# A change to a kernel

A Trainium2 kernel in raw Bass. Each change is traced through the code before it is run; then its result is given, and at the end why.

## The inputs

From the reference program:

~~~python
kernel_name = 'mk_conv_preact_d4_conv_nchw64_r2_3c5e35'
~~~

The reference program's inputs, by name, type and shape:

~~~text
x: float32 [4, 32, 32, 32]
L0_conv_W1: float32 [288, 32]
L0_conv_W2: float32 [2592, 32]
L0_conv_bias_w: float32 [32, 1, 1]
L1_conv_weight: float32 [32, 32, 3, 3]
L1_conv_bias: float32 [32]
L2_conv_W_in: float32 [32, 32]
L2_conv_b_in: float32 [32]
L2_conv_Wq: float32 [4, 32, 32, 3, 3]
L2_conv_Wk: float32 [4, 32, 32, 3, 3]
L2_conv_Wv: float32 [4, 32, 32, 3, 3]
L2_conv_Wproj: float32 [4, 4, 32, 32]
L2_conv_b_gates: float32 [4, 32]
L2_conv_W_out: float32 [32, 32]
L2_conv_b_out: float32 [32]
L3_conv_weights1: float32 [32, 32, 32, 32]
~~~

## The kernel

This version passes the check below. Parts that the changes do not touch are left out, as marked.

~~~python
from contextlib import ExitStack
import numpy as np
import concourse.bass as bass
from concourse import mybir
F32 = mybir.dt.float32
BF16 = mybir.dt.bfloat16
I32 = mybir.dt.int32
F32R = mybir.dt.float32r
ACT = mybir.ActivationFunctionType
ALU = mybir.AluOpType
AX = mybir.AxisListType
P = 128
B, C, H, W = 4, 32, 32, 32
HW = H * W
HALF = HW // 2
WP = W + 2
NP = WP * WP
# ... lines 18 to 20 left out
MAPS = [LINEAR, (0, 0), (0, 1), (1, 0), (1, 1), (1, -1), (2, 0), (0, 2), (1, 2), (1, -2), (2, 1), (2, -1), (2, 2), (2, -2)]
N_MAPS = len(MAPS)
PLANE = 386
# ... lines 24 to 37 left out
HEADS, HC = 4, 8
G = B * HEADS
KH = H - 2
KEYS = KH * KH
KHALF = KEYS // 2
DT = KEYS // P
KREST = KEYS - DT * P
KDIFF = KEYS
KW = KEYS + KHALF
# ... lines 47 to 52 stand in the diff
GATES = (0, 2, 3)
SCORE_RING = (0, 1, 2)
MAX_RING = (3, 4, 5)
O_RING = (6, 7)
XIN_BANKS = (0, 1, 2, 6, 3, 4, 5, 7)
PIECES = (slice(0, HALF), slice(HALF, HALF + HALF // 2), slice(HALF + HALF // 2, HW))
GATE_BANKS = ((3, 4, 5), (3, 4, 5), (0, 1, 2))
OUT_BANKS = (4, 7, 6)
# ... lines 61 to 71 stand in the diff
def attention_plan():
    stream, i = [], 0
    def put(kind, *rest):
# ... lines 75 to 93 stand in the diff
        n = min(MOVED, len(stream) - 1 - at)
        moved = stream[at + 1:at + 1 + n] + [stream[at]]
        numbers = sorted(item[1] for item in moved)
        stream[at:at + 1 + n] = [(item[0], k, *item[2:]) for item, k in zip(moved, numbers)]
    plan = []
    def take(n):
        while n > 0 and stream:
            item = stream.pop(0)
            plan.append(item)
            if item[0] != "split":
# ... lines 104 to 127 stand in the diff
                if prev[0] == 2 * B - 2:
                    later += [(step + 1, ("gates", 0)), (step + 2, ("cell", 0)), (step + 3, ("hidden", 0)),
                              (step + 4, ("out", 0))]
            plan += [item for at, item in later if at <= step]
            later = [(at, item) for at, item in later if at > step]
            prev = (s, t)
# ... lines 134 to 140 left out
CONSTS = {}
def _place(names):
    at = 0
    for name, n in names:
        CONSTS[name] = (at, n)
        at += n
    return at
N_FIRST = _place([("l0w", len(PAIRS) * 32), ("l0bias", 1)])
# ... lines 149 to 156 stand in the diff
def build(nc, x, consts, wmodes, out):
    ctx = ExitStack()
    with ctx:
        def sb(name, shape, dt=F32):
            return ctx.enter_context(nc.sbuf_tensor(name, shape, dt))
        def sem(name):
            return ctx.enter_context(nc.semaphore(name))
        xa = sb("xa", [P, HW])
# ... lines 165 to 175 stand in the diff
        vrest = sb("vrest", [P, B, P])
        ot = sb("ot", [P, 2, HALF])
        on = sb("on", [P, 2, HALF])
# ... lines 179 to 194 stand in the diff
            return cst[r0:r1, at:at + n]
# ... lines 196 to 205 stand in the diff
        l0t = arena_b[:, 8192 + B * HW:8192 + (B + 1) * HW]
        xst = arena_b[:, 0:B * H * WP].rearrange("p (b n) -> p b n", b=B)
        at = B * H * WP
        vs = arena_b[:, at:at + KEYS]
        at += KEYS
        k_first = arena_b[:, at:at + KHALF]
        k_diff = arena_b[:, at + KHALF:at + 2 * KHALF]
        assert at + 2 * KHALF <= 8192
        kparts = over(base_b, "kparts", 8192, [PARTS, KW + 2])
# ... lines 215 to 221 stand in the diff
        y1 = arena_b[:, 0:4 * HW]
        z1 = arena_b[:, 4 * HW:6 * HW]
# ... lines 224 to 229 stand in the diff
        wm_loaded = sem("wm_loaded")
        dve_step = sem("dve_step")
        padded = sem("padded")
        zeros_ready = sem("zeros_ready")
# ... lines 234 to 238 left out
        l0_half = sem("l0_half")
# ... lines 240 to 256 left out
        k_high = sem("k_high")
        k_low = sem("k_low")
        kd_ready = sem("kd_ready")
        q_high = sem("q_high")
        q_low = sem("q_low")
# ... lines 262 to 272 left out
        fixed_ready = sem("fixed_ready")
        rest_zeroed = sem("rest_zeroed")
        rest_ready = sem("rest_ready")
        mcols_zeroed = sem("mcols_zeroed")
        rep_act = sem("rep_act")
        rep_dve = sem("rep_dve")
        max_scored = sem("max_scored")
        max_read = sem("max_read")
# ... lines 281 to 286 stand in the diff
        o_read = sem("o_read")
        o_summed = sem("o_summed")
        o_scaled = sem("o_scaled")
        attn_ready = sem("attn_ready")
# ... lines 291 to 318 left out
        def window(image, py, px, y0, ny, nx):
            rows = image[:, (y0 + py) * WP:(y0 + py + ny) * WP].rearrange("p (y x) -> p y x", x=WP)
            return rows[:, :, px:px + nx]
        plan = attention_plan()
        def block_bank(i):
            return MAX_RING[i % len(MAX_RING)]
        blocks_read = {}
# ... lines 326 to 344 stand in the diff
                    act_copies += 1
                    blocks_read[item[1]] = (rep_act, act_copies)
# ... lines 347 to 354 stand in the diff
        def first_of_pair(i):
            return i + 1
        def mode_part(engine, k2, lh, g, part):
            rows = slice(32 * g, 32 * g + 32)
            half = slice(lh * MODES, (lh + 1) * MODES)
# ... lines 360 to 369 left out
        @block.sync
        def _(sp):
            for e in range(2):
                half = slice(e * HALF, (e + 1) * HALF)
# ... lines 374 to 379 stand in the diff
                half = slice(e * HALF, (e + 1) * HALF)
                sp.wait_ge(res_ready, e + 1)
                sp.dma_start(out[:, half], xb[:, half]).then_inc(stored, 16)
            sp.wait_ge(stored, 2 * 16)
        @block.gpsimd
        def _(pool):
            nc.gpsimd.memset(zeros[:], 0.0).then_inc(zeros_ready, 1)
# ... lines 387 to 394 left out
                pool.wait_ge(rsqrt_done, n + 1)
            rsqrt(0)
            pool.wait_ge(padded, 1)
            nc.gpsimd.memset(xst[:], 0.0).then_inc(xst_zeroed, 1)
# ... lines 399 to 409 stand in the diff
            nc.gpsimd.memset(xst[0:32, :, 0:WP], 0.0).then_inc(xin_ready, 1)
            pool.wait_ge(xin_act, 4)
            pool.wait_ge(xin_dve, 4)
            pool.wait_ge(xin_ready, 1)
            nc.gpsimd.memset(xst[64:96, :, (H - 1) * WP:H * WP], 0.0).then_inc(xin_ready, 1)
            pool.wait_ge(vt_ready, 2 + HEADS)
            pool.wait_ge(xin_ready, 2)
            nc.gpsimd.memset(vt[:, :, :, HC:HC + 1], 1.0).then_inc(vt_zeroed, 1)
            for h in range(HEADS):
# ... lines 419 to 435 stand in the diff
                    if n >= 2:
                        pool.wait_ge(attn_ready, n - 1)
                    nc.gpsimd.tensor_tensor(on[:, n % 2, :].rearrange("p (a c) -> p a c", c=32),
                                            ot[:, n % 2, :].rearrange("p (a c) -> p a c", c=32),
                                            rden[:, n % 2, :, None].to_broadcast([P, 16, 32]),
                                            ALU.mult).then_inc(o_scaled, 1)
            pool.wait_ge(scored, 2 * B * EXP_UNITS)
            nc.gpsimd.memset(arena_a[:, 0:8192], 0.0).then_inc(xm_zeroed, 1)
# ... lines 444 to 452 left out
        def _(act):
            act.wait_ge(padded, 1)
            for n0, n1 in CUTS:
                nc.scalar.activation(maps[:, 0, n0:n1], xp[:, n0:n1], ACT.Copy).then_inc(act_map, 1)
                nc.scalar.activation(maps[:, 1, n0:n1], xp[:, n0:n1], ACT.Square, scale=VOLTERRA_SCALE ** 0.5
                                     ).then_inc(act_map, 1)
            for e in range(2):
                act.wait_ge(l0_half, e + 1)
# ... lines 461 to 467 left out
            act.wait_ge(consts_loaded, 16)
# ... lines 469 to 474 left out
            nc.scalar.activation(k_first, ps[:, 0, 0:KHALF], ACT.Copy).then_inc(k_copied, 1)
            nc.scalar.activation(kparts[:, 0, 0:KHALF], ps[:, 0, 0:KHALF], ACT.Copy).then_inc(k_high, 1)
            act.wait_ge(kd_ready, 1)
            nc.scalar.activation(kparts[:, 0, KDIFF:KW], k_diff, ACT.Copy).then_inc(k_high, 1)
            nc.scalar.activation(kparts[:, 0, KHALF:KEYS], ps[:, 1, 0:KHALF], ACT.Copy).then_inc(k_high, 1)
            act.wait_ge(q_done, 1)
            nc.scalar.activation(qparts[:, 0, 0:HALF], ps[:, 2, :], ACT.Copy).then_inc(q_high, 1)
            for item in plan:
                if item[0] == "score":
                    n = item[1]
                    act.wait_ge(scored, n + 1)
                    if n >= PRING:
                        old_half, old = divmod(n - PRING, EXP_UNITS)
                        act.wait_ge(pv_done, old_half * (DT + 1) + old // HEADS + 1)
                    nc.scalar.activation(probs[:, n % PRING, :], ps[:, SCORE_RING[n % len(SCORE_RING)], :], ACT.Exp).then_inc(expd, 1)
                elif item[0] == "max" and item[4] == "diff":
                    i = item[1]
                    d = diffs.index(i)
                    act.wait_ge(max_scored, i + 1)
                    if d >= 3:
                        act.wait_ge(*blocks_read[first_of_pair(diffs[d - 3])])
# ... lines 496 to 515 stand in the diff
                elif item[0] == "vcopy":
                    act.wait_ge(v_done, 2)
                    nc.scalar.activation(vs.rearrange("p (a n) -> p a n", a=2), ps[:, 0:2, 0:KHALF],
                                         ACT.Copy).then_inc(vs_ready, 1)
                elif item[0] == "gates":
                    p = item[1]
                    act.wait_ge(gb_ready, 2)
                    for i in range(3):
                        act.wait_ge(gate_done, 3 * p + i + 1)
                        nc.scalar.activation(tmp3[:, i, PIECES[p]], piece_bank(GATE_BANKS[p][i], p), ACT.Tanh,
                                             bias=gb[:, i:i + 1], scale=1.0 if i == 1 else 0.5).then_inc(gate_act, 1)
# ... lines 527 to 532 left out
        def _(dve):
# ... lines 534 to 543 left out
            def norm_from_stats(src, dst):
                link(nc.vector.bn_aggr(small[:, 0:2], stats[:, :].rearrange("p (a b) -> p a b", b=6)))
                mean, var, v, y, t, nh = (small[:, i:i + 1] for i in range(6))
                nc.vector.tensor_scalar(nh, var, EPS, -0.5, ALU.add, ALU.mult).then_inc(dve_step, 1)
                chain[0] += 1
                nc.vector.tensor_scalar(v, var, EPS, None, ALU.add).then_inc(var_ready, 1)
# ... lines 550 to 563 left out
            for n0, n1 in CUTS:
                for m, (dy, dx) in list(enumerate(MAPS))[2:]:
                    at = dy * WP + dx
                    nc.vector.scalar_tensor_tensor(maps[:, m, n0:n1], xp[:, n0:n1], VOLTERRA_SCALE,
                                                   xp[:, at + n0:at + n1], ALU.mult, ALU.mult).then_inc(map_ready, 1)
            for e in range(2):
                dve.wait_ge(l0_half, e + 1)
# ... lines 571 to 578 left out
            nc.vector.scalar_tensor_tensor(xb[:], l0t, c_("l0bias"), xa[:], ALU.add, ALU.add).then_inc(l0_read, 1)
# ... lines 580 to 582 left out
            dve.wait_ge(consts_loaded, 16)
            dve.wait_ge(l1s_done, 1)
            for px in range(3):
                nc.vector.tensor_tensor(
                    l1s[:, px, :].rearrange("p (b o) -> p b o", b=B),
                    ps[0:96, 7, px * 32:(px + 1) * 32].unsqueeze(1).to_broadcast([96, B, 32]),
                    c_("dmask", 0, 96).unsqueeze(2).to_broadcast([96, B, 32]), ALU.mult).then_inc(l1s_ready, 1)
            for e in range(2):
                half = slice(e * HALF, (e + 1) * HALF)
# ... lines 592 to 604 left out
            nc.vector.tensor_scalar(xb[:], xc[:], c_("bout"), None, ALU.add).then_inc(l1_read, 1)
# ... lines 606 to 615 left out
            nc.vector.tensor_tensor(k_diff, ps[:, 1, 0:KHALF], k_first, ALU.subtract).then_inc(kd_ready, 1)
            dve.wait_ge(k_high, 1)
            nc.vector.tensor_tensor(kparts[:, 1, 0:KHALF], ps[:, 0, 0:KHALF], kparts[:, 0, 0:KHALF], ALU.subtract
                                    ).then_inc(k_low, 1)
            dve.wait_ge(kd_ready, 1)
            dve.wait_ge(k_high, 2)
            nc.vector.tensor_tensor(kparts[:, 1, KDIFF:KW], k_diff, kparts[:, 0, KDIFF:KW], ALU.subtract
                                    ).then_inc(k_low, 1)
            dve.wait_ge(k_high, 3)
            nc.vector.tensor_tensor(kparts[:, 1, KHALF:KEYS], ps[:, 1, 0:KHALF], kparts[:, 0, KHALF:KEYS], ALU.subtract
                                    ).then_inc(k_low, 1)
            dve.wait_ge(q_high, 1)
            nc.vector.tensor_tensor(qparts[:, 1, 0:HALF], ps[:, 2, :], qparts[:, 0, 0:HALF], ALU.subtract
                                    ).then_inc(q_low, 1)
            def split_max(s):
                dve.wait_ge(max_read, split_after[s])
                link(nc.vector.tensor_reduce(negm[:], mx[:], AX.X, ALU.max, negate=True))
                if s > 0:
# ... lines 634 to 641 stand in the diff
            for item in plan:
                if item[0] == "max" and item[4] != "diff":
                    _, i, _, a, kind = item
                    dve.wait_ge(max_scored, i + 1)
                    bank = ps[:, block_bank(i), 0:KHALF]
                    if i - 1 in diffs:
                        d = diffs.index(i - 1)
                        dve.wait_ge(max_relu, d + 1)
                        if d >= 2:
                            dve.wait_ge(*blocks_read[first_of_pair(diffs[d - 2])])
                        nc.vector.tensor_tensor_reduce(out=sums[:, d % 2, :], in0=bank, in1=relus[:, d % 3, :],
                                                       scale=1.0, scalar=-3.0e38, op0=ALU.add, op1=ALU.max,
                                                       accum_out=mx[:, a, 0:1]).then_inc(max_read, 1)
                    else:
                        e = 0 if kind == "first" else 1
                        nc.vector.tensor_reduce(mx[:, a, e:e + 1], bank, AX.X, ALU.max).then_inc(max_read, 1)
# ... lines 658 to 670 stand in the diff
                    bank = block_bank(i)
                    if what == "mean":
                        nc.vector.tensor_scalar(win9[:, 1, :], ps[:, bank, 0:9], 1.0 / KEYS, c_("bin"), ALU.mult, ALU.add
                                                ).then_inc(max_read, 1)
                    elif what == "value":
                        nc.vector.tensor_copy(a2[:], ps[:, bank, 0:1]).then_inc(max_read, 1)
                    else:
                        nc.vector.tensor_tensor(gb[:], ps[:, bank, 0:3], c_("gbias"), ALU.add).then_inc(max_read, 1)
                        dve.wait_ge(*blocks_read[i])
# ... lines 680 to 682 left out
                elif item[0] == "qsplit":
                    dve.wait_ge(q_high, 2)
                    nc.vector.tensor_tensor(qparts[:, 1, HALF:HW], ps[:, 6, :], qparts[:, 0, HALF:HW], ALU.subtract
                                            ).then_inc(q_low, 1)
# ... lines 687 to 703 left out
                elif item[0] == "read":
                    n = item[1]
                    dve.wait_ge(pv_done, (n + 1) * (DT + 1))
# ... lines 707 to 754 left out
            for i in range(2):
                src = banks(4 + 2 * i).rearrange("p (b c k jl) -> p b k jl c", b=B, c=C, jl=2)
# ... lines 757 to 784 left out
            for e in range(2):
                half = slice(e * HALF, (e + 1) * HALF)
# ... lines 787 to 789 left out
        def _(pe):
            mm = nc.tensor.matmul
# ... lines 792 to 831 left out
            for i in range(3):
                for r in range(3):
                    at = r * WP + i * PLANE
# ... lines 835 to 865 left out
            images = [slice(32 * b, 32 * b + 32) for b in range(B)]
            v2w = c_("v2w").rearrange("p (s o) -> p s o", o=32)
            proj2 = c_("proj2").rearrange("p (s o) -> p s o", o=32)
            for e in range(2):
                pe.wait_ge(xin_ready, e + 1)
                for px in range(3):
# ... lines 872 to 896 stand in the diff
                bank = ring_bank(i)
                if what == "mean":
                    pe.wait_ge(win_ready, 6)
                    last = mm(ps[:, bank, 0:9], c_("win"), win9[:, 0, :], start=True, stop=True)
                elif what == "value":
                    pe.wait_ge(*blocks_read[windows["mean"]])
# ... lines 903 to 905 left out
                else:
                    pe.wait_ge(*blocks_read[windows["value"]])
# ... lines 908 to 910 left out
                last.then_inc(max_scored, 1)
            def turn_values(part):
                if part == 0:
                    pe.wait_ge(vs_ready, 1)
                    pe.wait_ge(q_low, 2)
                    for t in range(4):
                        last = nc.tensor.transpose(ps[:, 6, t * P:(t + 1) * P], vs[:, t * P:(t + 1) * P], c_("ident"))
                else:
                    for t in range(4, DT):
                        nc.tensor.transpose(ps[:, 7, (t - 4) * P:(t - 3) * P], vs[:, t * P:(t + 1) * P], c_("ident"))
                    for h in range(HEADS):
                        last = mm(ps[32 * h:32 * h + KREST, 7, 3 * P:4 * P], vs[:, DT * P:KEYS], c_("ident"),
                                  start=True, stop=True)
                last.then_inc(vt_done, 1)
            def max_block(i, s, a, kind):
# ... lines 926 to 961 stand in the diff
                bank = O_RING[half % len(O_RING)]
                if t == 0 and half >= len(O_RING):
                    pe.wait_ge(o_read, half - len(O_RING) + 1)
                if t < DT:
                    pe.wait_ge(expd, n0 + HEADS)
# ... lines 967 to 970 left out
                else:
                    pe.wait_ge(expd, n0 + 1)
                    last = mm(ps[:, bank, :], vrest[:, half % B, :], probs[:, n0 % PRING, :], start=False,
                              stop=True, skip_group_check=True)
# ... lines 975 to 986 stand in the diff
                elif item[0] == "window":
                    of_window(*item[1:])
                elif item[0] == "conv":
                    _, what, e, px = item
                    if what == "q":
                        conv_tap((2, 6), qkv[:, 0], H, W, 0, q_done, e, px)
                    else:
                        if (e, px) == (0, 0):
                            pe.wait_ge(k_low, 3)
                        conv_tap((0, 1), qkv[:, 2], KH, KH, 1, v_done, e, px)
                elif item[0] == "vt":
                    turn_values(item[1])
                elif item[0] == "turn":
                    turn_maxima(*item[1:])
                elif item[0] == "score":
# ... lines 1002 to 1007 stand in the diff
                elif item[0] == "gates":
                    p = item[1]
                    if p == 0:
                        for i in range(len(MAX_RING)):
                            pe.wait_ge(*blocks_read[turn_of[2 * B - 1] - i])
# ... lines 1013 to 1015 left out
                    else:
                        pe.wait_ge(expd, 2 * B * EXP_UNITS)
# ... lines 1018 to 1037 left out
            for i, m in enumerate(("mt", "mrt")):
                pe.wait_ge(t2_ready, i + 1)
                src = tmp3[:, 1 + i, :].rearrange("p (c k) -> p c k", k=MODES)
# ... lines 1041 to 1097 left out
def layout_consts(i):
    c = np.zeros((P, N_CONST), np.float32)
    def put(name, value, rows=P):
        at, n = CONSTS[name]
        c[0:rows, at:at + n] = np.asarray(value).reshape(rows, n)
# ... lines 1103 to 1105 left out
    for s, (m, py, px) in enumerate(PAIRS):
        p, q = tap_pair(MAPS[m], py, px)
        l0[:, s, :] = w1[:, p] if MAPS[m] is LINEAR else w2[:, p, q]
    put("l0w", np.tile(l0, (B, 1, 1)))
    put("l0bias", np.tile(np.asarray(i["L0_conv_bias_w"]).reshape(32), B))
# ... lines 1111 to 1119 left out
    put("l1bias", np.tile(np.asarray(i["L1_conv_bias"]), B))
    put("win", blocks(np.asarray(i["L2_conv_W_in"]).T))
    put("bin", np.tile(np.asarray(i["L2_conv_b_in"]), B))
    qkv = np.stack([np.asarray(i["L2_conv_" + n])[0] for n in ("Wq", "Wk", "Wv")])
    put("qkv", qkv.transpose(3, 2, 0, 4, 1), 96)
    put("v2w", np.tile(np.asarray(i["L2_conv_Wv"])[2].reshape(32, C, 9).transpose(1, 2, 0), (B, 1, 1)))
    wproj = np.asarray(i["L2_conv_Wproj"])[list(GATES)]
    proj = np.zeros((HEADS, 32, 3, 32), np.float32)
    proj[:, 0:HC] = wproj[:, 0].reshape(3, 32, HEADS, HC).transpose(2, 3, 0, 1)
    put("proj", proj)
    put("proj2", np.tile(wproj[:, 2].transpose(2, 0, 1), (B, 1, 1)))
    put("gbias", np.tile(np.asarray(i["L2_conv_b_gates"])[list(GATES)].T, (B, 1)))
# ... lines 1132 to 1152 stand in the diff
    put("mt", blocks(m.T))
    put("mrt", blocks(m[neg].T))
    put("mnt", blocks(m[:, neg].T))
    order = np.arange(MODES).reshape(4, 2, 4).transpose(1, 0, 2).reshape(-1)
# ... lines 1157 to 1172 left out
~~~

## The check

Each version is built for the chip and then run in the instruction-level simulator with its race detector on. The run must end, and the outputs must be finite and agree with the reference within bounds. A version can fail by a data race, a semaphore race, a deadlock, NaN or inf, wrong values, a read of memory that it has not written, or a refusal by the build. The simulator fills memory that was never written with NaN and refuses most reads of bytes that still belong to an earlier tile.

## Change 1, to the kernel above

~~~diff
--- before.py
+++ after.py
@@ -47,6 +47,12 @@
 K_RANGES = (slice(0, KHALF), slice(KDIFF, KW), slice(KHALF, KEYS))
 PARTS = 2
 HALF_TILES = HALF // P
+SLOTS = G // 2
+ROW_TILE = P // 2
+STACK = PARTS * PARTS * HC
+M_ROW = STACK + 1
+MAX_ROWS = STACK + 1
+S_ROWS = M_ROW + PARTS
 ROWS_OF_MAX = HEADS * HALF_TILES
 EXP_UNITS = HEADS * DT + 1
 PRING = 8
@@ -61,11 +67,13 @@
 MODES = 32
 KG = MODES // 4
 FIRST_AHEAD = 16
-BLOCKS_PER_STEP = 4.6
+BLOCKS_PER_STEP = 4.4
+STEP = 's0 X s1 X s2 X V s3 X'
+REST_STEP = 's0 X V'
 MOVED = 4
-REPLICAS = tuple([("k", b, 0, "act"), ("k", b, 1, "dve"), ("k", b, 2, "act"), ("q", b, 0, "dve")] for b in range(B)
-                 ) + tuple([("q", b, 1, "act")] for b in range(B))
-REPLICA_AT = (1, 4, 8, 12)
+REPLICAS = [(what, j, n, engine) for j in range(2)
+            for what, n, engine in (("k", 0, "act"), ("q", 0, "dve"), ("k", 1, "act"), ("k", 2, "dve"))]
+ORDER_OF_MAX = [(2 * j + u) * HALF_TILES + qt for j in range(2) for qt in range(HALF_TILES) for u in range(2)]
 WINDOW_AT = {(2, 6): "mean", (2, 10): "value", (2, 14): "gate"}
 MODE_STAGES = [(k2, lh) for k2 in range(2) for lh in range(2)]
 POOL_MODES = 2
@@ -75,19 +83,18 @@
         nonlocal i
         stream.append((kind, i, *rest))
         i += 1
-    for r in REPLICAS[0]:
+    for r in REPLICAS[:4]:
         put("replica", *r)
     for s in range(2 * B):
-        due = list(REPLICAS[s + 1]) if s + 1 < 2 * B else []
-        for a in range(ROWS_OF_MAX):
-            pair = s < 1 or a % 8 in (0, 3, 6)
+        for p, a in enumerate(ORDER_OF_MAX):
+            if s == 0 and p == 4:
+                for r in REPLICAS[4:]:
+                    put("replica", *r)
+            pair = s < 1 or p % 8 in (0, 3, 6)
             for kind in (("diff", "first") if pair else ("first", "second")):
                 put("max", s, a, kind)
-            if a in REPLICA_AT and due:
-                put("replica", *due.pop(0))
-            if (s, a) in WINDOW_AT:
-                put("window", WINDOW_AT[(s, a)])
-        assert not due
+            if (s, p) in WINDOW_AT:
+                put("window", WINDOW_AT[(s, p)])
         stream.append(("split", s))
         put("turn", s)
     for at in [at for at, item in enumerate(stream) if item[0] == "turn"]:
@@ -104,24 +111,29 @@
                 n -= 1
     early = [("conv", "q", 1, px) for px in range(3)] + [("qsplit",)]
     early += [("conv", "v", e, px) for e in range(2) for px in range(3)] + [("vcopy",), ("vt", 0), ("vt", 1)]
-    take(len(REPLICAS[0]) + 2)
+    take(4 + 2)
     for item in early:
         plan.append(item)
         take(2)
-    take(len(REPLICAS[0]) + 2 * ROWS_OF_MAX + len(REPLICAS[1]) + 1 + FIRST_AHEAD - len(REPLICAS[0]) - 2 - 2 * len(early))
+    take(len(REPLICAS) + 2 * ROWS_OF_MAX + 1 + FIRST_AHEAD - 6 - 2 * len(early))
     due, prev, later, step = 0.0, None, [], 0
     for s in range(2 * B):
         for t in range(DT + 1):
-            units = HEADS if t < DT else 1
+            pattern = (STEP if t < DT else REST_STEP).split()
+            n0 = s * EXP_UNITS + t * HEADS
             due += BLOCKS_PER_STEP * (1.0 if t < DT else 0.6)
-            taken = 0
-            for h in range(units):
-                plan.append(("score", s * EXP_UNITS + t * HEADS + h))
-                k = int(due * (h + 1) / units + 1e-6)
-                take(k - taken)
-                taken = max(taken, k)
-                if prev and h == min(2, units - 1):
-                    plan.append(("values", *prev))
+            taken = places = 0
+            for what in pattern:
+                if what[0] == "s":
+                    plan.append(("score", n0 + int(what[1])))
+                elif what == "V":
+                    if prev:
+                        plan.append(("values", *prev))
+                else:
+                    places += 1
+                    k = int(due * places / pattern.count("X") + 1e-6)
+                    take(k - taken)
+                    taken = max(taken, k)
             due -= taken
             if prev and prev[1] == DT:
                 later += [(step, ("read", prev[0])), (step + 1, ("write", prev[0]))]
@@ -149,8 +161,8 @@
 N_CONST = N_FIRST
 for _name, _n in [("l1w", 3 * 32), ("bsel", 32), ("dmask", B), ("l1bias", 1), ("win", P), ("bin", 1), ("qkv", 3 * 3 * 32),
                   ("v2w", 9 * 32), ("proj", 3 * 32), ("proj2", 3 * 32), ("ones", P), ("gbias", 3), ("wout", P),
-                  ("bout", 1), ("selk", PARTS * P), ("selq", PARTS * P), ("orest", P), ("oall", P), ("ident", P),
-                  ("hmask", HEADS), ("jsum", 32), ("mt", P), ("mrt", P), ("mnt", P), ("mt_back", P),
+                  ("bout", 1), ("selk", 2 * PARTS * P), ("selq", 2 * PARTS * P), ("ident", P),
+                  ("hmask", 2 * HEADS), ("srows", 1), ("mrows", 1), ("jsum", 32), ("mt", P), ("mrt", P), ("mnt", P), ("mt_back", P),
                   ("mnt_back", P)]:
     CONSTS[_name] = (N_CONST, _n)
     N_CONST += _n
@@ -165,11 +177,12 @@
         xb = sb("xb", [P, HW])
         xc = sb("xc", [P, HW])
         xp = sb("xp", [P, XPW])
+        base_c = nc.sbuf_base
         cst = sb("cst", [P, N_CONST])
         stats = sb("stats", [P, 12])
         small = sb("small", [P, 16])
         base_a = nc.sbuf_base
-        arena_a = sb("arena_a", [P, N_MAPS * NP])
+        arena_a = sb("arena_a", [P, G * HALF + SLOTS * KW])
         base_b = nc.sbuf_base
         arena_b = sb("arena_b", [P, PRING * HALF + B * HW + KG * MODES * C])
         vt = sb("vt", [P, DT, G, 32])
@@ -179,16 +192,13 @@
         rden = sb("rden", [P, 2, 16])
         relus = sb("relus", [P, 3, KHALF])
         sums = sb("sums", [P, 2, KHALF], BF16)
-        fixed = sb("fixed", [P, 2 * PARTS * P + 3 * P], F32R)
-        mcols = sb("mcols", [P, HALF_TILES, P], F32R)
-        mrows = sb("mrows", [P, 2, HALF], F32R)
+        ident_r = sb("ident_r", [P, P], F32R)
         mx = sb("mx", [P, ROWS_OF_MAX, 2])
         negm = sb("negm", [P, ROWS_OF_MAX])
         wsum = sb("wsum", [P, 3, H])
         win9 = sb("win9", [P, 2, 9])
         a2 = sb("a2", [P, 1])
         gb = sb("gb", [P, 3])
-        l1s = sb("l1s", [96, 3, P])
         zeros = sb("zeros", [P, 512], BF16)
         def c_(name, r0=0, r1=P):
             at, n = CONSTS[name]
@@ -196,10 +206,15 @@
         maps = arena_a[:, 0:N_MAPS * NP].rearrange("p (m n) -> p m n", n=NP)
         def over(base, name, words, shape):
             return nc.alloc_sbuf_tensor_at(name, [P] + shape, F32R, offset=base + 4 * words)[:]
-        kst = over(base_a, "kst", 0, [B, KW])
-        qst = over(base_a, "qst", B * KW, [B, HW])
-        krest = over(base_a, "krest", B * KW + B * HW, [B, P])
-        TMP = B * KW + B * HW + B * P
+        qst = over(base_a, "qst", 0, [2, SLOTS, HALF])
+        kst = over(base_a, "kst", G * HALF, [SLOTS, KW])
+        krest = over(base_c, "krest", 0, [SLOTS, P])
+        mcols = over(base_c, "mcols", SLOTS * P + 3 * P, [P])
+        mt_sb = over(base_c, "mt_sb", SLOTS * P + 4 * P, [P])[0:2 * ROWS_OF_MAX]
+        assert SLOTS * P + 5 * P <= CONSTS["l0bias"][0]
+        qst_f, kst_f, mt_f = (r.bitcast(F32) for r in (qst, kst, mt_sb))
+        TMP = G * HALF
+        l1s = cst[0:96, SLOTS * P:SLOTS * P + 3 * P].rearrange("p (s m) -> p s m", s=3)
         xm = arena_a[:, 0:8192].rearrange("p (n m) -> p n m", m=64)
         tmp3 = arena_a[:, TMP:TMP + 6 * HW].rearrange("p (t n) -> p t n", n=HW)
         l0q = arena_b[:, 8192:8192 + B * HW].rearrange("p (b n) -> p b n", b=B)
@@ -215,7 +230,14 @@
         qparts = over(base_b, "qparts", 8192 + PARTS * (KW + 2), [PARTS, HW])
         at = 8192 + PARTS * (KW + 2) + PARTS * HW
         planes = arena_b[:, at:at + 3 * PLANE]
-        assert at + 3 * PLANE <= 16384
+        at += 3 * PLANE
+        at += -at % 8
+        pattern_f = arena_b[0:1 + PARTS, at:at + KEYS]
+        at += KEYS
+        at += -at % 8
+        select = over(base_b, "select", at, [2, 2, PARTS, P])
+        assert at + 4 * PARTS * P <= 16384
+        kparts_f, qparts_f = kparts.bitcast(F32), qparts.bitcast(F32)
         probs = arena_b[:, 0:PRING * HALF].rearrange("p (s n) -> p s n", n=HALF)
         attn = arena_b[:, PRING * HALF:PRING * HALF + B * HW].rearrange("p (b n) -> p b n", b=B)
         wm = arena_b[:, PRING * HALF + B * HW:]
@@ -224,6 +246,8 @@
         ps = ctx.enter_context(nc.psum_tensor("ps", [P, 8, 512], F32))
         def banks(i, n=2):
             return ps[:, i:i + n, :].rearrange("p a n -> p (a n)")
+        q_dram = nc.dram_tensor("q_scratch", [PARTS, 2, HC, G, HALF], F32, kind="Internal").ap()
+        k_dram = nc.dram_tensor("k_scratch", [PARTS, HC, G, KW], F32, kind="Internal").ap()
         x_loaded = [sem("x_loaded0"), sem("x_loaded1")]
         first_loaded = sem("first_loaded")
         consts_loaded = sem("consts_loaded")
@@ -281,6 +305,12 @@
         max_relu = sem("max_relu")
         m_split = sem("m_split")
         m_in = sem("m_in")
+        pattern_set = sem("pattern_set")
+        pattern_in = sem("pattern_in")
+        kd_written = sem("kd_written")
+        qd_written = [sem("qd_written0"), sem("qd_written1")]
+        k_in = [sem(f"k_in{i}") for i in range(1, 3)]
+        q_in = [sem(f"q_in{i}") for i in range(1, 4)]
         scored = sem("scored")
         expd = sem("expd")
         pv_done = sem("pv_done")
@@ -326,19 +356,18 @@
         diffs = []
         split_after = {}
         replicated = {}
+        copied = {}
         last_replica = 0
         vector_reads = act_copies = vector_copies = 0
         for item in plan:
             if item[0] == "split":
                 split_after[item[1]] = vector_reads
-            elif item[0] == "window" or (item[0] == "max" and item[4] != "diff"):
+            elif item[0] in ("window", "turn") or (item[0] == "max" and item[4] != "diff"):
                 vector_reads += 1
                 blocks_read[item[1]] = (max_read, vector_reads)
             elif item[0] == "max":
                 diffs.append(item[1])
                 blocks_read[item[1]] = (max_relu, len(diffs))
-            elif item[0] == "turn":
-                blocks_read[item[1]] = (m_in, item[2] + 1)
             elif item[0] == "replica":
                 last_replica = item[1]
                 if item[5] == "act":
@@ -347,8 +376,12 @@
                 else:
                     vector_copies += 1
                     blocks_read[item[1]] = (rep_dve, vector_copies)
-                later = B if (item[2], item[4]) == ("q", 1) else 0
-                replicated[later + item[3]] = (act_copies, vector_copies)
+                replicated[item[3]] = (act_copies, vector_copies)
+                copied[item[3], item[2], item[4]] = blocks_read[item[1]]
+        first_kind = {}
+        for item in plan:
+            if item[0] == "max" and item[3] == 0:
+                first_kind.setdefault(item[2], item[4])
         turn_of = {item[2]: item[1] for item in plan if item[0] == "turn"}
         def piece_bank(bank, p):
             return ps[:, bank, 0:PIECES[p].stop - PIECES[p].start]
@@ -374,6 +407,51 @@
                 sp.dma_start(xa[:, half], x[:, half]).then_inc(x_loaded[e], 16)
             sp.dma_start(cst[:, 0:N_FIRST], consts[:, 0:N_FIRST]).then_inc(first_loaded, 16)
             sp.dma_start(cst[:, N_FIRST:N_CONST], consts[:, N_FIRST:N_CONST]).then_inc(consts_loaded, 16)
+            sp.wait_ge(l0_half, 2)
+            sp.wait_ge(pattern_set, 1)
+            for u in range(2):
+                r0 = ROW_TILE * u + STACK
+                sp.dma_start(kst_f[r0:r0 + 1 + PARTS, 2:SLOTS, 0:KEYS],
+                             pattern_f.unsqueeze(1).to_broadcast([1 + PARTS, SLOTS - 2, KEYS])
+                             ).then_inc(pattern_in, 16)
+            zero_words = HALF // 2
+            for u in range(2):
+                r0 = ROW_TILE * u + STACK
+                sp.dma_start(qst_f.rearrange("p e s n -> p (e s n)")[r0:r0 + 32, 2 * HALF:].rearrange(
+                    "p (a n) -> p a n", n=zero_words), zeros[r0:r0 + 32, :].bitcast(F32).unsqueeze(1).to_broadcast(
+                        [32, (G - 2) * 2, zero_words])).then_inc(pattern_in, 16)
+            def stack_k(i, s0, s1):
+                for u in range(2):
+                    for v in range(PARTS):
+                        r0 = ROW_TILE * u + PARTS * HC * v
+                        src = k_dram.rearrange("t c (s u) n -> u (t c) s n", u=2)[u][:, s0:s1]
+                        sp.dma_start(kst_f[r0:r0 + PARTS * HC, s0:s1, :], src).then_inc(k_in[i], 16)
+            def stack_q(i, e, s0, s1):
+                for u in range(2):
+                    for v in range(PARTS):
+                        src = q_dram[v, e].rearrange("c (s u) n -> u c s n", u=2)[u][:, s0:s1]
+                        for t in range(PARTS):
+                            r0 = ROW_TILE * u + HC * (PARTS * v + t)
+                            sp.dma_start(qst_f[r0:r0 + HC, e, s0:s1, :], src).then_inc(q_in[i], 16)
+            sp.wait_ge(k_high, 3)
+            sp.dma_start(k_dram[0].rearrange("c g n -> g c n"), kparts_f[:, 0, 0:KW]).then_inc(kd_written, 16)
+            sp.wait_ge(k_low, 3)
+            sp.dma_start(k_dram[1].rearrange("c g n -> g c n"), kparts_f[:, 1, 0:KW]).then_inc(kd_written, 16)
+            for v, ready in enumerate((q_high, q_low)):
+                sp.wait_ge(ready, 1)
+                sp.dma_start(q_dram[v, 0].rearrange("c g n -> g c n"), qparts_f[:, v, 0:HALF]).then_inc(qd_written[0], 16)
+            sp.wait_ge(kd_written, PARTS * 16)
+            stack_k(0, 2, 4)
+            sp.wait_ge(qd_written[0], PARTS * 16)
+            stack_q(0, 0, 2, 4)
+            for v, ready in enumerate((q_high, q_low)):
+                sp.wait_ge(ready, 2)
+                sp.dma_start(q_dram[v, 1].rearrange("c g n -> g c n"), qparts_f[:, v, HALF:HW]).then_inc(qd_written[1], 16)
+            stack_k(1, 4, SLOTS)
+            stack_q(1, 0, 4, SLOTS)
+            sp.wait_ge(qd_written[1], PARTS * 16)
+            stack_q(2, 1, 0, SLOTS)
+            sp.wait_ge(pattern_in, 4 * 16)
             sp.wait_ge(max_scored, last_replica + 1)
             sp.dma_start(wm, wmodes).then_inc(wm_loaded, 16)
             for e in range(2):
@@ -399,11 +477,18 @@
             pool.wait_ge(vt_zeroed, 2)
             pool.wait_ge(xst_zeroed, 1)
             pool.wait_ge(l0_half, 2)
-            nc.gpsimd.tensor_copy(krest.rearrange("p b m -> p (b m)"), zeros[:]).then_inc(rest_zeroed, 1)
+            for i in range(2):
+                nc.gpsimd.tensor_copy(krest[:, i * SLOTS // 2:(i + 1) * SLOTS // 2].rearrange("p s m -> p (s m)"), zeros[:]
+                                      ).then_inc(rest_zeroed, 1)
+            pool.wait_ge(consts_loaded, 16)
+            nc.gpsimd.tensor_copy(pattern_f, c_("mrows", 0, 1 + PARTS).to_broadcast([1 + PARTS, KEYS])
+                                  ).then_inc(pattern_set, 1)
             rsqrt(1)
             pool.wait_ge(consts_loaded, 16)
-            nc.gpsimd.tensor_copy(fixed[:], cst[:, CONSTS["selk"][0]:CONSTS["ident"][0] + P]).then_inc(fixed_ready, 1)
-            nc.gpsimd.tensor_copy(mcols[:].rearrange("p t m -> p (t m)"), zeros[:]).then_inc(mcols_zeroed, 1)
+            nc.gpsimd.tensor_copy(select[0:32].rearrange("p a j s m -> p (a j s m)"),
+                                  cst[0:32, CONSTS["selk"][0]:CONSTS["ident"][0]]).then_inc(fixed_ready, 1)
+            nc.gpsimd.tensor_copy(ident_r[:], c_("ident")).then_inc(fixed_ready, 1)
+            nc.gpsimd.tensor_copy(mcols[:], zeros[:, 0:P]).then_inc(mcols_zeroed, 1)
             rsqrt(2)
             pool.wait_ge(xin_act, 2)
             pool.wait_ge(xin_dve, 2)
@@ -419,17 +504,36 @@
                 pool.wait_ge(vt_zeroed, 3 + h)
                 nc.gpsimd.memset(vrest[32 * h:32 * h + KREST, :, 32 * h + HC:32 * h + HC + 1], 1.0
                                  ).then_inc(vt_zeroed, 1)
-            pool.wait_ge(rest_zeroed, 1)
+            pool.wait_ge(rest_zeroed, 2)
             pool.wait_ge(vt_zeroed, 3 + HEADS)
+            rests = [0]
+            def rest_tiles(b):
+                for u in range(2):
+                    r = slice(ROW_TILE * u, ROW_TILE * u + S_ROWS)
+                    nc.gpsimd.tensor_tensor(
+                        krest[r, 2 * b:2 * b + 2, :].rearrange("p s (h k) -> p s h k", h=HEADS)[:, :, :, 0:KREST],
+                        kst[r, 2 * b:2 * b + 2, DT * P:KEYS].unsqueeze(2).to_broadcast([S_ROWS, 2, HEADS, KREST]),
+                        c_("hmask", r.start, r.stop).rearrange("p (s h) -> p s h", s=2).unsqueeze(3).to_broadcast(
+                            [S_ROWS, 2, HEADS, KREST]), ALU.mult).then_inc(rest_ready, 1)
+                rests[0] += 2
+                pool.wait_ge(rest_ready, rests[0])
+            pool.wait_ge(rep_act, replicated[1][0])
+            pool.wait_ge(rep_dve, replicated[1][1])
+            rest_tiles(0)
+            pool.wait_ge(pattern_in, 4 * 16)
             for item in plan:
-                if item[0] == "replica" and item[2] == "k" and item[4] == 2:
-                    _, i, _, b, _, _ = item
-                    pool.wait_ge(*blocks_read[i])
-                    nc.gpsimd.tensor_tensor(
-                        krest[:, b, :].rearrange("p (h k) -> p h k", h=HEADS)[:, :, 0:KREST],
-                        kst[:, b, DT * P:KEYS].unsqueeze(1).to_broadcast([P, HEADS, KREST]),
-                        c_("hmask").unsqueeze(2).to_broadcast([P, HEADS, KREST]), ALU.mult).then_inc(rest_ready, 1)
-                    pool.wait_ge(rest_ready, b + 1)
+                if item[0] == "turn":
+                    s = item[2]
+                    e, b = divmod(s, B)
+                    pool.wait_ge(*blocks_read[item[1]])
+                    for u in range(2):
+                        r0 = ROW_TILE * u + M_ROW
+                        n = PARTS * 2 * HALF_TILES
+                        pool.dma_start(qst_f[r0:r0 + PARTS, e, 2 * b:2 * b + 2, :].rearrange("p s n -> p (s n)"),
+                                       mt_f[n * u:n * (u + 1), :]).then_inc(m_in, 16)
+                    if 1 <= s < B:
+                        pool.wait_ge(k_in[min(s, 2) - 1], 4 * 16)
+                        rest_tiles(s)
                 elif item[0] == "read" and item[1] < 2 * B - 1:
                     n = item[1]
                     pool.wait_ge(o_summed, n + 1)
@@ -496,20 +600,13 @@
                     nc.scalar.activation(relus[:, d % 3, :], ps[:, block_bank(i), 0:KHALF], ACT.Relu
                                          ).then_inc(max_relu, 1)
                 elif item[0] == "replica" and item[5] == "act":
-                    _, i, what, b, n, _ = item
+                    _, i, what, j, n, _ = item
                     act.wait_ge(max_scored, i + 1)
                     if what == "k":
-                        nc.scalar.activation(kst[:, b, K_RANGES[n]], ps[:, block_bank(i), 0:KHALF], ACT.Copy
-                                             ).then_inc(rep_act, 1)
+                        nc.scalar.activation(kst[:, j, K_RANGES[n]], ps[:, block_bank(i), 0:KHALF], ACT.Identity,
+                                             bias=c_("srows")).then_inc(rep_act, 1)
                     else:
-                        nc.scalar.activation(qst[:, b, n * HALF:(n + 1) * HALF], ps[:, block_bank(i), :], ACT.Copy
-                                             ).then_inc(rep_act, 1)
-                elif item[0] == "turn":
-                    _, i, s = item
-                    act.wait_ge(max_scored, i + 1)
-                    if s >= 2:
-                        act.wait_ge(scored, (s - 1) * EXP_UNITS)
-                    nc.scalar.activation(mrows[:, s % 2, :], ps[:, block_bank(i), :], ACT.Copy).then_inc(m_in, 1)
+                        nc.scalar.activation(qst[:, n, j, :], ps[:, block_bank(i), :], ACT.Copy).then_inc(rep_act, 1)
                 elif item[0] == "qsplit":
                     act.wait_ge(q_done, 2)
                     nc.scalar.activation(qparts[:, 0, HALF:HW], ps[:, 6, :], ACT.Copy).then_inc(q_high, 1)
@@ -634,8 +731,9 @@
                     dve.wait_ge(max_scored, turn_of[s - 1] + 1)
                 else:
                     dve.wait_ge(mcols_zeroed, 1)
-                high, low = (mcols[:, :, j:P:32].rearrange("p t h -> p h t") for j in range(2))
-                whole = negm[:].rearrange("p (h t) -> p h t", t=HALF_TILES)
+                of_m = mcols[:, 0:2 * ROWS_OF_MAX].rearrange("p (u v j t) -> p v j u t", u=2, v=PARTS, j=2)
+                high, low = of_m[:, 0], of_m[:, 1]
+                whole = negm[:].rearrange("p (j u t) -> p j u t", j=2, u=2)
                 link(nc.vector.tensor_copy(high, whole))
                 nc.vector.tensor_tensor(low, whole, high, ALU.subtract).then_inc(m_split, 1)
             dve.wait_ge(l1_read, 4)
@@ -658,13 +756,19 @@
                 elif item[0] == "split":
                     split_max(item[1])
                 elif item[0] == "replica" and item[5] == "dve":
-                    _, i, what, b, n, _ = item
+                    _, i, what, j, n, _ = item
                     dve.wait_ge(max_scored, i + 1)
                     if what == "k":
-                        nc.vector.tensor_copy(kst[:, b, K_RANGES[n]], ps[:, block_bank(i), 0:KHALF]).then_inc(rep_dve, 1)
+                        nc.vector.tensor_scalar(kst[:, j, K_RANGES[n]], ps[:, block_bank(i), 0:KHALF], c_("srows"), None,
+                                                ALU.add).then_inc(rep_dve, 1)
                     else:
-                        nc.vector.tensor_copy(qst[:, b, n * HALF:(n + 1) * HALF], ps[:, block_bank(i), :]
-                                              ).then_inc(rep_dve, 1)
+                        nc.vector.tensor_copy(qst[:, n, j, :], ps[:, block_bank(i), :]).then_inc(rep_dve, 1)
+                elif item[0] == "turn":
+                    _, i, s = item
+                    dve.wait_ge(max_scored, i + 1)
+                    if s > 0:
+                        dve.wait_ge(m_in, 2 * 16 * s)
+                    nc.vector.tensor_copy(mt_sb[:], ps[0:2 * ROWS_OF_MAX, block_bank(i), 0:P]).then_inc(max_read, 1)
                 elif item[0] == "window":
                     _, i, what = item
                     dve.wait_ge(max_scored, i + 1)
@@ -872,25 +976,22 @@
                     conv_tap((0, 1), qkv[:, 1], KH, KH, 1, k_done, e, px)
             for px in range(3):
                 conv_tap((2, 6), qkv[:, 0], H, W, 0, q_done, 0, px)
-            selk = fixed[:, 0:PARTS * P].rearrange("p (s m) -> p s m", s=PARTS)
-            selq = fixed[:, PARTS * P:2 * PARTS * P].rearrange("p (s m) -> p s m", s=PARTS)
-            orest, oall, ident_r = (fixed[:, (2 * PARTS + k) * P:(2 * PARTS + k + 1) * P] for k in range(3))
             def ring_bank(i):
                 if i >= len(MAX_RING):
                     pe.wait_ge(*blocks_read[i - len(MAX_RING)])
                 return block_bank(i)
-            def replica(i, what, b, n):
+            def replica(i, what, j, n):
                 bank = ring_bank(i)
-                r = images[b]
+                r = images[0]
                 if what == "k":
                     pe.wait_ge(k_low, n + 1)
                     for u in range(PARTS):
-                        last = mm(ps[:, bank, 0:KHALF], selk[r, u], kparts[r, u, K_RANGES[n]],
+                        last = mm(ps[:, bank, 0:KHALF], select[r, 0, j, u], kparts[r, u, K_RANGES[n]],
                                   start=(u == 0), stop=(u == 1))
                 else:
                     pe.wait_ge(q_low, n + 1)
                     for v in range(PARTS):
-                        last = mm(ps[:, bank, :], selq[r, v], qparts[r, v, n * HALF:(n + 1) * HALF],
+                        last = mm(ps[:, bank, :], select[r, 1, j, v], qparts[r, v, n * HALF:(n + 1) * HALF],
                                   start=(v == 0), stop=(v == 1))
                 last.then_inc(max_scored, 1)
             def of_window(i, what):
@@ -926,36 +1027,35 @@
                 bank = ring_bank(i)
                 e, b = divmod(s, B)
                 h, qt = divmod(a, HALF_TILES)
-                r = slice(32 * h, 32 * h + 32)
+                j, u = divmod(h, 2)
+                r = slice(ROW_TILE * u, ROW_TILE * u + MAX_ROWS)
                 at = {"first": 0, "second": KHALF, "diff": KDIFF}[kind]
-                q0 = e * HALF + qt * P
-                mm(ps[:, bank, 0:KHALF], qst[r, b, q0:q0 + P], kst[r, b, at:at + KHALF],
+                mm(ps[:, bank, 0:KHALF], qst[r, e, 2 * b + j, qt * P:(qt + 1) * P], kst[r, 2 * b + j, at:at + KHALF],
                    start=True, stop=True).then_inc(max_scored, 1)
             def turn_maxima(i, s):
                 bank = ring_bank(i)
                 pe.wait_ge(m_split, s + 1)
-                for qt in range(HALF_TILES):
-                    last = mm(ps[:, bank, qt * P:(qt + 1) * P], mcols[:, qt, :], ident_r, start=True, stop=True)
-                last.then_inc(max_scored, 1)
+                mm(ps[:, bank, 0:P], mcols[:], ident_r[:], start=True, stop=True).then_inc(max_scored, 1)
             def score_tile(n):
                 half, i = divmod(n, EXP_UNITS)
                 e, b = divmod(half, B)
-                if i == 0:
-                    pe.wait_ge(m_in, half + 1)
                 bank = SCORE_RING[n % len(SCORE_RING)]
                 if n >= len(SCORE_RING):
                     pe.wait_ge(expd, n - len(SCORE_RING) + 1)
-                queries = slice(e * HALF, (e + 1) * HALF)
+                if i == 0:
+                    pe.wait_ge(m_in, 2 * 16 * (half + 1))
                 if i < HEADS * DT:
                     t, h = divmod(i, HEADS)
-                    r = slice(32 * h, 32 * h + 32)
-                    mm(ps[:, bank, :], kst[r, b, t * P:(t + 1) * P], qst[r, b, queries], start=True, stop=False)
-                    last = mm(ps[:, bank, :], oall[r], mrows[r, half % 2, :], start=False, stop=True)
+                    j, u = divmod(h, 2)
+                    r = slice(ROW_TILE * u, ROW_TILE * u + S_ROWS)
+                    last = mm(ps[:, bank, :], kst[r, 2 * b + j, t * P:(t + 1) * P], qst[r, e, 2 * b + j, :],
+                              start=True, stop=True)
                 else:
                     if half < B:
-                        pe.wait_ge(rest_ready, b + 1)
-                    mm(ps[:, bank, :], krest[:, b, :], qst[:, b, queries], start=True, stop=False)
-                    last = mm(ps[:, bank, :], orest, mrows[:, half % 2, :], start=False, stop=True)
+                        pe.wait_ge(rest_ready, 2 * (b + 1))
+                    for j in range(2):
+                        last = mm(ps[:, bank, :], krest[:, 2 * b + j, :], qst[:, e, 2 * b + j, :],
+                                  start=(j == 0), stop=(j == 1))
                 last.then_inc(scored, 1)
             def values(half, t):
                 n0 = half * EXP_UNITS + t * HEADS
@@ -975,12 +1075,19 @@
                 last.then_inc(pv_done, 1)
             proj = c_("proj").rearrange("p (s o) -> p s o", o=32)
             windows = {item[2]: item[1] for item in plan if item[0] == "window"}
-            pe.wait_ge(fixed_ready, 1)
+            pe.wait_ge(fixed_ready, 2)
             for item in plan:
                 if item[0] == "max":
-                    if item[3:5] == (0, "diff") or item[3:5] == (0, "first"):
-                        pe.wait_ge(rep_act, replicated[item[2]][0])
-                        pe.wait_ge(rep_dve, replicated[item[2]][1])
+                    _, _, s, a, kind = item
+                    if s == 0 and a % (2 * HALF_TILES) == 0 and kind == "diff":
+                        for what, n in (("q", 0), ("k", 0), ("k", 1)):
+                            pe.wait_ge(*copied[a // (2 * HALF_TILES), what, n])
+                    elif s in (1, 2) and a == 0 and kind == first_kind[s]:
+                        pe.wait_ge(pattern_in, 4 * 16)
+                        pe.wait_ge(k_in[s - 1], 4 * 16)
+                        pe.wait_ge(q_in[s - 1], 8 * 16)
+                    elif s == B and a == 0 and kind == first_kind[s]:
+                        pe.wait_ge(q_in[2], 8 * 16)
                     max_block(*item[1:])
                 elif item[0] == "replica":
                     replica(*item[1:5])
@@ -1002,6 +1109,8 @@
                     if item[1] == 0:
                         pe.wait_ge(vt_zeroed, 3 + HEADS)
                         pe.wait_ge(vt_ready, 2 + HEADS)
+                        pe.wait_ge(rep_act, replicated[1][0])
+                        pe.wait_ge(rep_dve, replicated[1][1])
                     score_tile(item[1])
                 elif item[0] == "values":
                     values(*item[1:])
@@ -1132,21 +1241,26 @@
     put("wout", blocks(np.asarray(i["L2_conv_W_out"]).T))
     put("bout", np.tile(np.asarray(i["L2_conv_b_out"]), B))
     put("ident", np.eye(P, dtype=np.float32))
-    copy_of = np.zeros((2, PARTS, HEADS, HC, HEADS, PARTS, PARTS, HC), np.float32)
+    copy_of = np.zeros((2, 2, PARTS, HEADS, HC, 2, ROW_TILE), np.float32)
     for h in range(HEADS):
+        j, u = divmod(h, 2)
         for k in range(HC):
-            for u in range(PARTS):
-                copy_of[0, u, h, k, h, u, :, k] = 1
-                copy_of[1, u, h, k, h, :, u, k] = 1
-    copy_of = copy_of.reshape(2, PARTS, 32, P).transpose(0, 2, 1, 3)
-    put("selk", np.tile(copy_of[0], (B, 1, 1)))
-    put("selq", np.tile(copy_of[1], (B, 1, 1)))
-    orest = np.zeros((HEADS, 32, HEADS, 32), np.float32)
-    for h in range(HEADS):
-        orest[h, :, h, 0:KREST] = 1
-    put("orest", orest)
-    put("oall", np.ones((P, P), np.float32))
-    put("hmask", np.repeat(np.eye(HEADS, dtype=np.float32), 32, axis=0))
+            for part in range(PARTS):
+                for other in range(PARTS):
+                    copy_of[0, j, part, h, k, u, HC * (PARTS * other + part) + k] = 1
+                    copy_of[1, j, part, h, k, u, HC * (PARTS * part + other) + k] = 1
+    copy_of = copy_of.reshape(2, 2 * PARTS, 32, P).transpose(0, 2, 1, 3)
+    put("selk", copy_of[0], 32)
+    put("selq", copy_of[1], 32)
+    hmask = np.zeros((2, ROW_TILE, 2, HEADS), np.float32)
+    srows = np.zeros((2, ROW_TILE), np.float32)
+    for u in range(2):
+        for j in range(2):
+            hmask[u, :, j, 2 * j + u] = 1
+        srows[u, M_ROW:S_ROWS] = 1
+    put("hmask", hmask)
+    put("srows", srows)
+    put("mrows", [0] + [1] * PARTS, 1 + PARTS)
     put("jsum", np.tile(np.eye(32, dtype=np.float32), (4, 1)))
     m = transform_matrix(MODES)
     neg = -np.arange(MODES) % MODES
~~~

### Trace

1. Hunks in order.
   - Constants: `SLOTS`=8, `ROW_TILE`=64, `STACK`=2·2·8=32, `M_ROW`=33, `MAX_ROWS`=33, `S_ROWS`=35.
   - `REPLICAS` covers only image 0. The maxima are reordered and the plan is paced by `STEP`.
   - The constant table gets new `selk`, `selq`, `hmask`, `srows` and `mrows`.
   - `arena_a` is resized. `fixed`, `mrows` and the `l1s` tile go. The overlays `qst`, `kst` and `krest` are laid out anew, `mcols`, `mt_sb` and `select` are overlays too, and `pattern_f` is a slice of `arena_b`.
   - DRAM scratch and new DMA semaphores are added.
   - `blocks_read` for turns moves to `max_read`.
   - Sync gains the pattern, scratch and stack DMAs.
   - Pool gains the pattern build, `rest_tiles` and the `m_in` DMAs.
   - ACT and DVE copies change. DVE takes the turn copy.
   - PE contracts over 33 or 35 rows per 64-row tile.
   - The host layout follows.

2. Arena B layout. KEYS=900, KHALF=450, KW=1350. `kparts` runs 8192 to 10896, `qparts` to 12944, `planes` to 14102 (aligned 14104), `pattern_f` to 15004 (aligned 15008), and `select` to 16032. This is under 16384. The later `wm` DMA overwrites all of it. It stands after `kd_written`, both `qd_written` waits, `pattern_in >= 64` and `max_scored >= last_replica + 1`, so the DMA readers and the PE readers are finished. Closed.

3. SBUF growth. `arena_a` goes from 14·1156=16184 to 8192+10800=18992 words, +2808. Removed are `fixed` 896, `mcols` 512, `mrows` 1024 and `l1s` 384, total 2816. `ident_r` adds 128 and the constants add 1034-772=262. The net is about 382 words. The growth is small, and the total cannot be formed because XPW and PAIRS are left out.

4. Overlays in `cst`. `krest` takes words 0 to 1024, `l1s` to 1408, `mcols` to 1536 and `mt_sb` to 1664, all inside `l0w` by the assert. Could the Pool zeroing race with PE reads of `l0w`? `pool.wait_ge(l0_half, 2)` stands before it. DVE writes `l1s` after the same count. Closed as far as the printed lines go.

5. Row layout. `selk` puts K part t at rows 8·(2·other+t), and `selq` puts Q part v at rows 8·(2v+other). `stack_k` copies (t c) to rows 16v+8t+c, and `stack_q` writes `HC * (PARTS * v + t)`. All four part products occur in both forms. In DRAM g=4b+h splits as s=2b+j, u=h%2, which matches `2 * b + j`. Consistent.

6. Maxima path. `negm` index a=(2j+u)·4+t matches `"p (j u t)"`. Columns of `mcols` are (u v j t), 32 in all. The product with `ident_r` puts them on rows 0 to 31. The two m DMAs move 16 rows of 128 words each into 2 rows of 1024: v picks the row, j the slot, t the 128-column piece. Right order.

7. Semaphore counts.
   - `m_in` gets 2·16 per turn. DVE waits `2 * 16 * s` before rewriting `mt_sb`, so turns do not overlap, and PE waits 32·(half+1).
   - Each `k_in` gets 4 DMAs (64), each `q_in` 8 (128), and `pattern_in` 4 (64).
   - Every wait asks for the full total. The Trainium skill's page on DMA says only the full count means landed, and these waits obey it.

8. Ordering of the m rows. Zero rows 32 to 63 of `qst` are written by DMA for every (e, slot) except e=0, slots 0 and 1. `pool.wait_ge(pattern_in, 4 * 16)` precedes the m DMAs. The e=0 slots 0 and 1 get all 128 rows from the `selq` replica, zeros included. `rest_tiles(0)` waits for the replica copies, `rest_tiles(s)` for s=1 to 3 waits for `k_in` and the pattern, and `krest` was zeroed first. Closed.

9. Deadlock. Maxima of s=1 wait for `k_in[0]` and `q_in[0]`. Sync needs `k_low` 3 and `q_low` 1 for these, which DVE signals before its plan loop. `q_in[1]` needs `q_low` 2 from `("qsplit",)`, which is in the early part of the plan. No cycle shows.

10. Contraction rows of a maximum. `r = slice(ROW_TILE * u, ROW_TILE * u + MAX_ROWS)` is rows 0 to 32 of each half, partitions 0 to 32 or 64 to 96. Row 32 is outside the 32 stacked rows. Who writes row 32 of `kst` before it is read?
    - Slots 0 and 1: the replica copies write all 128 partitions over all three `K_RANGES`, including KDIFF:KW. Covered.
    - Slots 2 to 7: `stack_k` writes r0 to r0+16 for v=0 and v=1, so rows 0 to 31 only. The pattern DMA writes `kst_f[r0:r0 + 1 + PARTS, 2:SLOTS, 0:KEYS]`, so row 32 at columns 0 to 899 only.
    - Row 32 of slots 2 to 7 at columns 900 to 1349 has no write under the name `kst`.

11. Is that range read? `"diff": KDIFF` gives `kst[r, 2 * b + j, 900:1350]`. For s≥1 a pair with `diff` occurs at p%8 in (0, 3, 6), so at six of the sixteen places of every s. For s=1 to 3 and s=5 to 7, b is 1 to 3 and the slots are 2 to 7. Row 32 is therefore read in each of these.

12. What bytes lie there? `kst` starts at word 8192 of the arena and slot n at 8192+1350n. The diff range of slot 2 is 11792 to 12242, inside `maps`, which ends at 16184. Those are old finite map values, and `qst` row 32 is 0, so they add nothing. Slot 5 has 15842 to 16292, so its last 108 words lie past `maps`. Slot 6 has 17192 to 17642 and slot 7 has 18542 to 18992, entirely past it. These words exist only since this change. The other printed views of the arena reach lower: `xm` to 8192 and `tmp3` to 14336. No printed line initialises them.

13. Does the zero in Q protect? The simulator filled those words with NaN, and 0·NaN is NaN in the matmul sum over K. With s=2 and b=2, p=3 gives a=(0+1)·4+1=5, so h=1, j=0, slot 4, diff range 14492 to 14942: finite. p=8 starts j=1 with a=8, so slot 5, u=0, row 32. Columns 342 to 449 of the diff block become NaN. ACT's Relu reads this block next. For s=3, slots 6 and 7 repeat it over the full width.

14. Other row ranges. Scores use rows 0 to 34 but only columns 0:896 of `kst`, and `krest` takes 896:900. Both are inside the pattern write. The hole affects only diff blocks.

15. Weighing. The DMA counts, overlays and part layout close. The certain fault on every schedule is row 32 of `kst` beyond KEYS: never written for slots 6 and 7 and the tail of slot 5, yet contracted by each diff maximum there. Nothing checks the read itself in this arena, so it should surface as NaN out of the matmul or its readers. A classification as an unwritten read is the near alternative. The forecast is a NaN on the way, first met in the maxima of s=2.

Verdict before the run: it produces NaN or inf (chance of passing: 10 in 100).

### Result

The version read memory that it had not written, or went out of bounds.

~~~text
RuntimeError: Attempt to read data for sbuf tensor kst_50 (id: 31) accessed memory that's potentially conflicting with
  - arena_a (line 173, 
~~~

## Trying a fix

Step 10 found it: row 32 of kst, slots 2 to 7, columns 900 to 1349, is never written as kst. The message's read of kst_50 (id 31) meets bytes that may belong to arena_a, line 173; its list is cut there. The repair writes zeros there.

~~~diff
--- before.py
+++ after.py
@@ -415,4 +415,9 @@
                              pattern_f.unsqueeze(1).to_broadcast([1 + PARTS, SLOTS - 2, KEYS])
                              ).then_inc(pattern_in, 16)
+            for u in range(2):
+                r0 = ROW_TILE * u + STACK
+                sp.dma_start(kst_f[r0:r0 + 1, 2:SLOTS, KEYS:KW],
+                             pattern_f[0:1, 0:KHALF].unsqueeze(1).to_broadcast([1, SLOTS - 2, KHALF])
+                             ).then_inc(pattern_in, 16)
             zero_words = HALF // 2
             for u in range(2):
@@ -452,5 +457,5 @@
             sp.wait_ge(qd_written[1], PARTS * 16)
             stack_q(2, 1, 0, SLOTS)
-            sp.wait_ge(pattern_in, 4 * 16)
+            sp.wait_ge(pattern_in, 6 * 16)
             sp.wait_ge(max_scored, last_replica + 1)
             sp.dma_start(wm, wmodes).then_inc(wm_loaded, 16)
@@ -521,5 +526,5 @@
             pool.wait_ge(rep_dve, replicated[1][1])
             rest_tiles(0)
-            pool.wait_ge(pattern_in, 4 * 16)
+            pool.wait_ge(pattern_in, 6 * 16)
             for item in plan:
                 if item[0] == "turn":
@@ -1084,5 +1089,5 @@
                             pe.wait_ge(*copied[a // (2 * HALF_TILES), what, n])
                     elif s in (1, 2) and a == 0 and kind == first_kind[s]:
-                        pe.wait_ge(pattern_in, 4 * 16)
+                        pe.wait_ge(pattern_in, 6 * 16)
                         pe.wait_ge(k_in[s - 1], 4 * 16)
                         pe.wait_ge(q_in[s - 1], 8 * 16)
~~~

Two DMAs copy the zero row of pattern_f to partitions 32 and 96, the only hole in the diff operand. Their columns miss every other kst write. All three pattern_in waits rise to 96, so PE reads after landing and wm overwrites the source later. No space is added. The risk is a second fault behind this one, in the many overlays or left-out lines. Chance of passing: 80 in 100.

The patched version passed the check.

The run confirms that the hole in row 32 was the refused read and that three waits for 96 close without deadlock; the patched version was not run on a chip. It cures the fault: zeros are written there and the 64-row layout stays, at the price of two more DMAs. "Their columns miss every other kst write" is false: `stack_k` and the replica copies write columns 900 to 1349 too, in other rows or slots.

## Why change 1 failed

The rule comes from the check's own statement: most reads of bytes that still belong to an earlier tile are refused, and here the zero in the other operand of the matmul did not excuse the read. The first such read is at s=1, p=0, slot 2. Before the change, each maximum contracted 32 rows, all filled by replica copies over 128 partitions.

On a chip (not run) the zero in `qst` cancels finite leftovers. Slots 6 and 7 and the tail of slot 5 lie beyond `maps`, where the leftovers are unknown, and Inf or NaN there would spoil the maximum.

The trace in hindsight. The trace found the right rows and columns but not the kind of failure: NaN was forecast, and the check refused the read. Steps 10 and 11 decided it.

Step 12's "so they add nothing" holds for the sum but clears nothing: the map bytes belong to `arena_a`, and reading them is itself the fault. Step 15's forecast of a NaN "first met in the maxima of s=2" failed, since the read of slot 2 at s=1, p=0 is already refused. Its "certain fault" is also too narrow: it names slots 6 and 7 and the tail of slot 5, while the read is a fault in each of slots 2 to 7. Step 15's "Nothing checks the read itself in this arena" is false, as the message shows.

Step 13's NaN chain was not reached, because the earlier read stopped the run, and the matmul reads of slots 5 to 7 that it starts from would be refused too, before any NaN could form. Steps 3 and 4 leaned on left-out lines; the patched version, which keeps those sizes and overlays, passed.

To carry over. When a contraction gains rows beyond those the data copies fill, check every column range that each kind of matmul reads on the added rows, here `KDIFF:KW` against a pattern of `KEYS`. To this check, a zero in the other operand does not excuse unwritten or foreign bytes under an overlay.
